# A change to a kernel

A Trainium2 kernel in raw Bass. Each change is traced through the code before it is run; then its result is given, and at the end why.

## The inputs

From the reference program:

~~~python
kernel_name = 'mk_xattn_ffn_d1_seqx_r2_9b4629'
~~~

The reference program's inputs, by name, type and shape:

~~~text
x: float32 [8, 1024, 512]
ctx_768: float32 [8, 64, 384]
L0_xattn_Wq: float32 [512, 512]
L0_xattn_Wk: float32 [384, 512]
L0_xattn_Wv: float32 [384, 512]
L0_xattn_Wo: float32 [512, 512]
L0_xattn_bo: float32 [512]
L0_ffn_w_gate: float32 [2048, 512]
L0_ffn_w_up: float32 [2048, 512]
L0_ffn_w_down: float32 [512, 2048]
~~~

## The kernel

This version passes the check below.

~~~python
from contextlib import ExitStack
import concourse.bass as bass
from concourse import mybir
P = 128
D = 512
F = 2048
NB = 8
LC = 64
CD = 384
NT = 64
TPB = NT // NB
EPS = 1e-5
L = 6
R = 11
ALU = mybir.AluOpType
ACT = mybir.ActivationFunctionType
AX_X = mybir.AxisListType.X
F32 = mybir.dt.float32
F16 = mybir.dt.float16
BF16 = mybir.dt.bfloat16
I16 = mybir.dt.int16
I32 = mybir.dt.int32
RABS = bass.bass_isa.ReduceOp.absmax
def xattn_ffn(nc, x, ctx_768, Wq, Wk, Wv, Wo, bo, w_gate, w_up, w_down, out):
    x_t = x.rearrange("b (t p) d -> (b t) p d", p=P)
    out_t = out.rearrange("b (t p) d -> (b t) p d", p=P)
    ctx_v = ctx_768.rearrange("b l d -> (b l) d").rearrange("(a p) d -> p a d", p=P)
    wk_v = Wk.rearrange("(c p) n -> p c n", p=P)
    wv_v = Wv.rearrange("(c p) n -> p c n", p=P)
    wq_v = Wq.rearrange("(c p) n -> p c n", p=P)
    wo_v = Wo.rearrange("(c p) n -> p c n", p=P)
    wg_v = w_gate.rearrange("(c o p) k -> c p o k", c=4, p=P)
    wu_v = w_up.rearrange("(c o p) k -> c p o k", c=4, p=P)
    wd_v = w_down.rearrange("(c p) f -> c p f", p=P)
    with ExitStack() as ctx:
        def sb(name, shape, dt):
            return ctx.enter_context(nc.sbuf_tensor(name, shape, dt))
        def sem(name):
            return ctx.enter_context(nc.semaphore(name))
        wgT = sb("wgT", [P, 16, 4, P], BF16)
        wW = sb("wW", [P, 8192], F32)
        wuT = wW[:, 0:4096].bitcast(BF16).rearrange("p (o k f) -> p o k f", o=16, k=4)
        wdT = wW[:, 4096:8192].bitcast(BF16).rearrange("p (c d) -> p c d", c=16)
        ctx_sb = wW[:, 4096:5632].rearrange("p (a d) -> p a d", a=4)
        wk_sb = wW[:, 6144:7680].rearrange("p (c n) -> p c n", c=3)
        raw_up = wW[:, :].rearrange("p (c n) -> p c n", c=4)
        FF = sb("FF", [P, 10240], F32)
        raw_f = FF[:, 0:8192].rearrange("p (c n) -> p c n", c=4)
        q16w = [FF[:, 8192 + 1024 * n:9216 + 1024 * n].bitcast(I16) for n in range(2)]
        h = FF[:, 0:4096].rearrange("p (s n) -> p s n", s=2)
        q16h = FF[:, 4096:5120].bitcast(I16)
        qbh = FF[:, 5120:6144].bitcast(BF16)
        hT = FF[:, 6144:8192].bitcast(BF16).rearrange("p (s c t) -> p s c t", s=2, c=16)
        xc2 = FF[:, 8192:8704]
        q16x = FF[:, 8704:8960].bitcast(I16)
        qbx = FF[:, 8960:9216].bitcast(BF16)
        qxT = FF[:, 9216:9728].bitcast(BF16).rearrange("p (s k t) -> p s k t", s=2, k=4)
        MV = sb("MV", [P, 8192], F32)
        wq_sb = MV[:, 4096:6144].rearrange("p (c n) -> p c n", c=4)
        wv_sb = MV[:, 6144:7680].rearrange("p (c n) -> p c n", c=3)
        def part(b, k):
            o = 4096 * (b % 2) + 1024 * k
            return MV[:, o:o + 1024].bitcast(F16).rearrange("p (c n) -> p c n", c=4)
        AT = sb("AT", [P, 1536], F32)
        ctxT = AT[:, :].rearrange("p (c r) -> p c r", c=3)
        E = AT[:, 0:1024].rearrange("p (s n) -> p s n", s=2)
        phl = AT[:, 1024:1536].bitcast(F16).rearrange("p (s n) -> p s n", s=2)
        phl_row = AT[:, 1024:1536].bitcast(F16)
        kT = sb("kT", [P, 4, D], F32)
        vT = sb("vT", [P, 4, D], F32)
        kbd = sb("kbd", [P, 4, P], F32)
        vbd = sb("vbd", [P, 4, P], F32)
        wo_sb = sb("wo_sb", [P, 4, D], F32)
        wqT = sb("wqT", [P, 4, D], F32)
        bo_sb = sb("bo_sb", [P, D], F32)
        ident = sb("ident", [P, P], F32)
        ones = sb("ones", [P, P], F32)
        xr = sb("xr", [P, R, D], F32)
        xn = sb("xn", [P, D], F32)
        xhl = sb("xhl", [P, 2, D], F16)
        xT = sb("xT", [P, 2, 8, P], F16)
        pT = sb("pT", [P, 2, 8, P], F16)
        dump = pT[:, :, :, :].rearrange("p s c t -> p (s c t)")
        bns = sb("bns", [P, 2, 2, 6], F32)
        mv1 = sb("mv1", [P, NT, 2], F32)
        mv2 = sb("mv2", [P, NT, 2], F32)
        ve1 = sb("ve1", [P, NT], F32)
        ve2 = sb("ve2", [P, NT], F32)
        rs1 = sb("rs1", [P, NT], F32)
        rs2 = sb("rs2", [P, NT], F32)
        mx = sb("mx", [P, 2, 8], F32)
        den = sb("den", [P, 2, 2, 8], F32)
        rd = sb("rd", [P, 2, 8], F32)
        am = sb("am", [P, 2, NT], F32)
        hm = sb("hm", [P, 4], F32)
        t1 = sb("t1", [P, NT], F32)
        r1 = sb("r1", [P, NT], F32)
        c1 = sb("c1", [P, NT], F32)
        sg = sb("sg", [P, NT], F32)
        su = sb("su", [P, NT], F32)
        t2 = sb("t2", [P, NT], F32)
        r2 = sb("r2", [P, NT], F32)
        c2 = sb("c2", [P, NT], F32)
        sd = sb("sd", [P, NT], F32)
        wsum = sb("wsum", [P, 3, 4], F32)
        wst = sb("wst", [P, 3, 4], F32)
        mxq = sb("mxq", [P, 2, 4, NB], F32)
        mxw = sb("mxw", [P, 2, 1 + NB], F32)
        mxa = sb("mxa", [P, 2, 1 + NB], F32)
        e2 = sb("e2", [P, 2, NB], F32)
        inv = sb("inv", [P, 2, NB], F32)
        fwd = sb("fwd", [P, 2, NB], F32)
        bck = sb("bck", [P, 2, NB], F32)
        half = sb("half", [P, 1], F32)
        PS = [ctx.enter_context(nc.psum_tensor(f"ps{n}", [P, 512], F32)) for n in range(8)]
        G, U = PS[0:2], PS[2:4]
        pS, pA, pY, pX = PS[4], PS[5], PS[6], PS[7]
        l_ctx = sem("l_ctx")
        l_wk = sem("l_wk")
        l_wv = sem("l_wv")
        l_wq = sem("l_wq")
        l_wo = sem("l_wo")
        l_bo = sem("l_bo")
        l_w = [[sem(f"l_w{m}{c}") for c in range(4)] for m in range(3)]
        l_x = [sem(f"l_x{r}") for r in range(R)]
        o_y = [sem(f"o_y{r}") for r in range(R)]
        t_w = [[sem(f"t_w{m}{c}") for c in range(4)] for m in range(3)]
        t_x = [sem(f"t_x{n}") for n in range(2)]
        t_p = [sem(f"t_p{n}") for n in range(2)]
        t_q = [sem(f"t_q{n}") for n in range(2)]
        t_h = [sem(f"t_h{n}") for n in range(2)]
        p_set = sem("p_set")
        a_set = sem("a_set")
        v_set = sem("v_set")
        g_id = sem("g_id")
        g_c = sem("g_c")
        v_kb = sem("v_kb")
        v_vb = sem("v_vb")
        p_X = sem("p_X")
        v_mx = sem("v_mx")
        v_mw = sem("v_mw")
        g_mx = sem("g_mx")
        v_ch = sem("v_ch")
        v_sc = sem("v_sc")
        a_hi = sem("a_hi")
        v_lo = sem("v_lo")
        v_ws = sem("v_ws")
        a_ws = sem("a_ws")
        p_ws = sem("p_ws")
        v_wc = sem("v_wc")
        a_wq = sem("a_wq")
        v_wn = sem("v_wn")
        v_st1 = sem("v_st1")
        g_ve1 = sem("g_ve1")
        g_rs1 = sem("g_rs1")
        v_xn = sem("v_xn")
        a_xh = sem("a_xh")
        g_xl = sem("g_xl")
        g_xb = sem("g_xb")
        p_S = sem("p_S")
        v_sub = sem("v_sub")
        a_exp = sem("a_exp")
        v_rd = sem("v_rd")
        g_pn = sem("g_pn")
        a_ph = sem("a_ph")
        g_pl = sem("g_pl")
        p_A = sem("p_A")
        v_x1 = sem("v_x1")
        v_st2 = sem("v_st2")
        g_ve2 = sem("g_ve2")
        g_rs2 = sem("g_rs2")
        v_c1 = sem("v_c1")
        a_qx = sem("a_qx")
        v_qx = sem("v_qx")
        p_g = sem("p_g")
        p_u = sem("p_u")
        a_si = sem("a_si")
        v_h = sem("v_h")
        v_c2 = sem("v_c2")
        a_qh = sem("a_qh")
        v_qh = sem("v_qh")
        p_Y = sem("p_Y")
        v_y = sem("v_y")
        FIRST, LAST = -L - 1, NT + 1
        AHEAD = L - 2
        T0, PRE, STEP = 80.0, 7.0, 17.0
        def at(s, f):
            return T0 + (STEP if s >= 0 else PRE) * (s + f)
        def norm_at(s, f, name):
            t = s + L + 1
            if t == 0:
                return FIRST_T[name]
            return at(s - 1 if t <= AHEAD else s, f)
        def run(work):
            for _, _, piece in sorted((when, n, piece) for n, (when, piece) in enumerate(work)):
                piece()
        def jit_at(b, r):
            if b == 1:
                return at(r // 2 - 2, r % 2 * .5)
            return at(TPB * (b - 1) - L + r, 0)
        SETUP = 15
        SET_T = [5, 6, 7, 8.5, 13.7, 16.3, 18.8, 21.4, 21.9, 22.4, 22.9, 23.4, 26, 28.5, 31.1]
        SET_E = [5.8, 6.7, 7.5, 13.7, 16.3, 18.9, 21.4, 21.9, 22.4, 22.8, 23.2, 26, 28.5, 31, 33.5]
        RND_T = [35, 36, 37, 38, 42, 42.5, 43, 43.5]
        MAX_T = [22.6, 39.5]
        MAXW_T = [9.5, 12.8]
        ABS_T = [[16.5, 19.5, 22.5, 25], [27.5, 30, 39, 39.2], [47, 51, 55, 59]]
        ABS_ACT = [[1, 3], [3], []]
        MEAN_T = [25.9, 41.5, 61.5]
        TERN_T = [[27, 29, 31, 38.8], [42.5, 44.5, 46.5, 48.5], [62.5, 64.5, 66.5, 68.5]]
        FIRST_T = {"stats": 12.0, "rstd": 12.2, "norm": 12.9, "hi": 13.0, "lo": 14.0}
        raws = [raw_f, raw_up, raw_f]
        xr_row = xr[:, :, :].rearrange("p r d -> p (r d)")
        def nat(m, c):
            if m == 0:
                return xr_row[:, 1536 + 1024 * c:2560 + 1024 * c].bitcast(BF16)
            src = wW if m == 1 else FF
            return src[:, 2048 * c + 1024:2048 * c + 2048].bitcast(BF16)
        def sums_done(eng, m):
            eng.wait_ge(v_ws, sum(4 - len(ABS_ACT[n]) for n in range(m + 1)))
            eng.wait_ge(a_ws, sum(len(ABS_ACT[n]) for n in range(m + 1)))
        def setup_dst(r):
            if r < 3:
                return ctxT[:, r, :]
            if r < 7:
                return kT[:, r - 3, :]
            if r < 11:
                return wqT[:, r - 7, :]
            return vT[:, r - 11, :]
        def setup_done(eng, r):
            eng.wait_ge(a_set, r // 2 + 1)
            if r >= 1:
                eng.wait_ge(v_set, (r - 1) // 2 + 1)
        FIRST_BANKS = [pS, pA, pX, PS[3], PS[0], PS[1], PS[2], PS[3]]
        def bank_of(n):
            return FIRST_BANKS[n] if n < 8 else pX
        block = ctx.enter_context(nc.Block())
        @block.sync
        def _(eng):
            work = []
            def load_x(t):
                r = t % R
                if t >= R:
                    eng.wait_ge(o_y[r], 16 * (t // R))
                elif t >= 3:
                    eng.wait_ge(t_w[0][(t - 3) // 2], 16)
                eng.dma_start(xr[:, r, :], x_t[t]).then_inc(l_x[r], 16)
            def load_gate(c):
                eng.dma_start(raw_f[:, c, :].rearrange("p (o k) -> p o k", o=4), wg_v[c]).then_inc(l_w[0][c], 16)
            def load_up(c):
                if c >= 2:
                    eng.wait_ge(p_set, 3 if c == 2 else 7)
                eng.dma_start(raw_up[:, c, :].rearrange("p (o k) -> p o k", o=4), wu_v[c]).then_inc(l_w[1][c], 16)
            def turn_w(m, c):
                eng.wait_ge(v_wn, 4 * m + c + 1)
                if m == 0:
                    dst = wgT[:, 4 * c:4 * c + 4, :, :].rearrange("p o k f -> p (o k) f")
                elif m == 1:
                    if c in (1, 3):
                        eng.wait_ge(t_w[1][c // 2], 16)
                    dst = wuT[:, 4 * c:4 * c + 4, :, :].rearrange("p o k f -> p (o k) f")
                else:
                    if c == 0:
                        eng.wait_ge(t_w[1][2], 16)
                        eng.wait_ge(t_w[1][3], 16)
                    dst = wdT[:, :, c * P:(c + 1) * P]
                eng.dma_start_transpose(dst, nat(m, c)).then_inc(t_w[m][c], 16)
            def store_y(t):
                eng.wait_ge(v_y, t + 1)
                eng.dma_start(out_t[t], xr[:, t % R, :]).then_inc(o_y[t % R], 16)
            def turn_h(t):
                eng.wait_ge(v_qh, t + 1)
                if t >= 2:
                    eng.wait_ge(p_Y, t - 1)
                eng.dma_start_transpose(hT[:, t % 2, :, :], qbh).then_inc(t_h[t % 2], 16)
            def turn_x(t):
                eng.wait_ge(a_xh, t + 1)
                eng.wait_ge(g_xl, t + 1)
                if t >= 2:
                    eng.wait_ge(p_S, t - 1)
                eng.dma_start_transpose(xT[:, t % 2, :, :], xhl[:, :, :].rearrange("p a n -> p (a n)")).then_inc(t_x[t % 2], 16)
            def turn_q(t):
                eng.wait_ge(v_qx, t + 1)
                if t >= 2:
                    eng.wait_ge(p_u, 4 * (t - 1))
                eng.dma_start_transpose(qxT[:, t % 2, :, :], qbx).then_inc(t_q[t % 2], 16)
            def turn_p(t):
                eng.wait_ge(a_ph, t + 1)
                eng.wait_ge(g_pl, t + 1)
                if t == 0:
                    eng.wait_ge(a_ws, sum(len(cs) for cs in ABS_ACT))
                if t >= 2:
                    eng.wait_ge(p_A, t - 1)
                eng.dma_start_transpose(pT[:, t % 2, :, :], phl_row).then_inc(t_p[t % 2], 16)
            def setup_loads():
                eng.dma_start(ctx_sb, ctx_v).then_inc(l_ctx, 16)
                eng.dma_start(wk_sb, wk_v).then_inc(l_wk, 16)
                eng.dma_start(wq_sb, wq_v).then_inc(l_wq, 16)
                load_x(0)
                eng.dma_start(wo_sb[:, :, :], wo_v).then_inc(l_wo, 16)
                eng.dma_start(bo_sb[:, :], bo.rearrange("(a n) -> a n", a=1).to_broadcast([P, D])).then_inc(l_bo, 16)
                for c in range(4):
                    load_gate(c)
                eng.dma_start(wv_sb, wv_v).then_inc(l_wv, 16)
                load_up(0)
                load_up(1)
                load_x(1)
                turn_x(0)
                load_up(2)
                load_up(3)
                load_x(2)
            work.append((0.0, setup_loads))
            for m in range(3):
                for c in range(4):
                    work.append((TERN_T[m][c] + 3, lambda m=m, c=c: turn_w(m, c)))
            for s in range(FIRST, LAST + 1):
                i, j = s, s + L
                if 0 <= i - 2 < NT:
                    work.append((at(s, .05), lambda t=i - 2: store_y(t)))
                if 3 <= j + 3 < NT:
                    work.append((at(s - 1 if j < 4 else s, .07), lambda t=j + 3: load_x(t)))
                if 0 <= i - 1 < NT:
                    work.append((at(s, .2), lambda t=i - 1: turn_h(t)))
                if 1 <= j + 1 < NT:
                    work.append((at(s, -.15 if j + 1 <= AHEAD else .45), lambda t=j + 1: turn_x(t)))
                if 0 <= i + 1 < NT:
                    work.append((at(s, .72), lambda t=i + 1: turn_q(t)))
                if 0 <= j < NT:
                    work.append((at(s, .8), lambda t=j: turn_p(t)))
            run(work)
            for r in range(R):
                eng.wait_ge(o_y[r], 16 * ((NT - 1 - r) // R + 1))
        @block.gpsimd
        def _(eng):
            work = []
            def constants():
                eng.memset(ident[:, :], 0.0).then_inc(g_id, 1)
                eng.memset(half[:, :], -0.5).then_inc(g_c, 1)
                eng.wait_ge(g_id, 1)
                eng.affine_select(out=ident[:, :], in_=ident[:, :], compare_op=ALU.not_equal, fill=1.0,
                                  base=0, pattern=[[-1, P]], channel_multiplier=1).then_inc(g_id, 1)
                eng.memset(ones[:, :], 1.0).then_inc(g_c, 1)
                eng.memset(kbd[:, :, :], 0.0).then_inc(g_c, 1)
                eng.memset(vbd[:, :, :], 0.0).then_inc(g_c, 1)
                eng.wait_ge(g_c, 4)
            def all_max(m):
                eng.wait_ge(v_mw, m + 1)
                eng.wait_ge(v_mx, m + 1)
                eng.partition_all_reduce(mxa[:, m, :], mxw[:, m, :], P, RABS).then_inc(g_mx, 1)
            def rstd(t, k):
                mv, ve, rs, done, mid, end = ((mv1, ve1, rs1, v_st1, g_ve1, g_rs1),
                                              (mv2, ve2, rs2, v_st2, g_ve2, g_rs2))[k]
                eng.wait_ge(done, t + 1)
                eng.tensor_scalar(ve[:, t:t + 1], mv[:, t, 1:2], EPS, None, ALU.add).then_inc(mid, 1)
                eng.wait_ge(mid, t + 1)
                eng.tensor_tensor(rs[:, t:t + 1], ve[:, t:t + 1], half[:, :], ALU.pow).then_inc(end, 1)
            def x_lo(t):
                eng.wait_ge(a_xh, t + 1)
                if t >= 1:
                    eng.wait_ge(t_x[(t - 1) % 2], 16 * ((t - 1) // 2 + 1))
                eng.tensor_tensor(xhl[:, 1, :], xn[:, :], xhl[:, 0, :], ALU.subtract).then_inc(g_xl, 1)
                if t == 0:
                    eng.wait_ge(l_bo, 16)
                eng.tensor_tensor(xr[:, t % R, :], xr[:, t % R, :], bo_sb[:, :], ALU.add).then_inc(g_xb, 1)
            def p_norm(j):
                eng.wait_ge(a_exp, j + 1)
                eng.wait_ge(v_rd, j + 1)
                Ej = E[:, j % 2, :].rearrange("p (h l) -> p h l", h=8)
                eng.tensor_tensor(Ej, Ej, rd[:, j % 2, :].unsqueeze(2).to_broadcast([P, 8, LC]),
                                  ALU.mult).then_inc(g_pn, 1)
                eng.wait_ge(g_pn, j + 1)
                eng.wait_ge(a_ph, j + 1)
                if j >= 1:
                    eng.wait_ge(t_p[(j - 1) % 2], 16 * ((j - 1) // 2 + 1))
                eng.tensor_tensor(phl[:, 1, :], E[:, j % 2, :], phl[:, 0, :], ALU.subtract).then_inc(g_pl, 1)
            work.append((0.0, constants))
            work.append((MAX_T[0], lambda: all_max(0)))
            work.append((MAX_T[1], lambda: all_max(1)))
            for s in range(FIRST, LAST + 1):
                i, j = s, s + L
                if 0 <= j + 1 < NT:
                    work.append((norm_at(s, .1, "rstd"), lambda t=j + 1: rstd(t, 0)))
                if 0 <= i + 1 < NT:
                    work.append((at(s, .12), lambda t=i + 1: rstd(t, 1)))
                if 0 <= j + 1 < NT:
                    work.append((norm_at(s, .4, "lo"), lambda t=j + 1: x_lo(t)))
                if 0 <= j < NT:
                    work.append((at(s, .7), lambda t=j: p_norm(t)))
            run(work)
        @block.scalar
        def _(eng):
            work = []
            def evac(r):
                eng.wait_ge(p_set, r + 1)
                eng.activation(setup_dst(r), PS[r % 4][:, :], ACT.Copy).then_inc(a_set, 1)
            def hi(b, r):
                n = 8 * b + r
                eng.wait_ge(p_X, n + 1)
                eng.wait_ge(v_sc, r // 4 + 1)
                if b == 1 and r % 4 == 0:
                    setup_done(eng, SETUP - 1)
                    eng.wait_ge(g_mx, 1)
                if b >= 2 and r % 4 == 0:
                    eng.wait_ge((p_S, p_A)[r // 4], TPB * (b - 1))
                eng.activation(part(b, 2 * (r // 4))[:, r % 4, :], bank_of(n)[:, :], ACT.Copy,
                               scale=fwd[:, r // 4, b:b + 1]).then_inc(a_hi, 1)
            def abs_sum(m, c):
                n = sum(len(cs) for cs in ABS_ACT[:m]) + ABS_ACT[m].index(c)
                eng.wait_ge(l_w[m][c], 16)
                if n >= 1:
                    eng.wait_ge(a_ws, n)
                eng.activation(dump, raws[m][:, c, :], ACT.Abs, accum_out=wsum[:, m, c:c + 1]).then_inc(a_ws, 1)
            def tern(m, c):
                n = 4 * m + c
                if c == 0:
                    eng.wait_ge(v_wc, m + 1)
                eng.wait_ge(l_w[m][c], 16)
                if n >= 2:
                    eng.wait_ge(v_wn, n - 1)
                eng.activation(q16w[n % 2], raws[m][:, c, :], ACT.Copy, scale=wst[:, m, 2:3]).then_inc(a_wq, 1)
                if m == 0:
                    eng.wait_ge(a_wq, n + 1)
                    eng.dma_start(raw_f[:, c, :], wd_v[c]).then_inc(l_w[2][c], 16)
            def silu(i, f):
                n = 4 * i + f
                eng.wait_ge(p_g, n + 1)
                if n == 0:
                    for c in range(4):
                        eng.wait_ge(t_w[2][c], 16)
                if f == 0 and i >= 2:
                    eng.wait_ge(a_qh, i - 1)
                eng.activation(h[:, i % 2, f * 512:(f + 1) * 512], G[n % 2][:, :], ACT.Silu,
                               scale=sg[:, i:i + 1]).then_inc(a_si, 1)
            def quant_h(t):
                eng.wait_ge(v_c2, t + 1)
                if t >= 1:
                    eng.wait_ge(v_qh, t)
                eng.activation(q16h, h[:, t % 2, :], ACT.Copy, scale=c2[:, t:t + 1]).then_inc(a_qh, 1)
            def x_hi(t):
                eng.wait_ge(v_xn, t + 1)
                if t >= 1:
                    eng.wait_ge(t_x[(t - 1) % 2], 16 * ((t - 1) // 2 + 1))
                eng.activation(xhl[:, 0, :], xn[:, :], ACT.Copy).then_inc(a_xh, 1)
            def expo(j):
                eng.wait_ge(v_sub, j + 1)
                eng.activation(E[:, j % 2, :], E[:, j % 2, :], ACT.Exp,
                               scale=bck[:, 0, j // TPB:j // TPB + 1]).then_inc(a_exp, 1)
            def p_hi(j):
                eng.wait_ge(g_pn, j + 1)
                if j >= 1:
                    eng.wait_ge(t_p[(j - 1) % 2], 16 * ((j - 1) // 2 + 1))
                eng.activation(phl[:, 0, :], E[:, j % 2, :], ACT.Copy).then_inc(a_ph, 1)
            def quant_x(t):
                eng.wait_ge(v_c1, t + 1)
                if t >= 1:
                    eng.wait_ge(v_qx, t)
                eng.activation(q16x, xc2, ACT.Copy, scale=c1[:, t:t + 1]).then_inc(a_qx, 1)
            for r in range(0, SETUP, 2):
                work.append((SET_E[r], lambda r=r: evac(r)))
            for r in range(8):
                work.append((RND_T[r] + .6, lambda r=r: hi(0, r)))
            for m in range(3):
                for c in range(4):
                    if c in ABS_ACT[m]:
                        work.append((ABS_T[m][c], lambda m=m, c=c: abs_sum(m, c)))
                    work.append((TERN_T[m][c], lambda m=m, c=c: tern(m, c)))
            for b in range(1, NB):
                for r in range(8):
                    work.append((jit_at(b, r) + 7.14, lambda b=b, r=r: hi(b, r)))
            for s in range(FIRST, LAST + 1):
                i, j = s, s + L
                if 0 <= i - 1 < NT:
                    work.append((at(s, .02), lambda t=i - 1: quant_h(t)))
                if 0 <= i < NT:
                    for f, w in enumerate((.1, .4, .6, .9)):
                        work.append((at(s, w), lambda i=i, f=f: silu(i, f)))
                if 0 <= j + 1 < NT:
                    work.append((norm_at(s, .35, "hi"), lambda t=j + 1: x_hi(t)))
                if 0 <= j < NT:
                    work.append((at(s, .5), lambda t=j: expo(t)))
                    work.append((at(s, .72), lambda t=j: p_hi(t)))
                if 0 <= i + 1 < NT:
                    work.append((at(s, .62), lambda t=i + 1: quant_x(t)))
            run(work)
        @block.vector
        def _(eng):
            work = []
            ch = [0]
            def link(ins):
                ch[0] += 1
                ins.then_inc(v_ch, 1)
                eng.wait_ge(v_ch, ch[0])
            def evac(r):
                eng.wait_ge(p_set, r + 1)
                eng.tensor_copy(setup_dst(r), PS[r % 4][:, :]).then_inc(v_set, 1)
            def max_w(m):
                eng.wait_ge((l_wq, l_wo)[m], 16)
                src = (wq_sb, wo_sb[:, :, :])[m]
                eng.tensor_reduce(mxw[:, m, 0:1], src.rearrange("p c n -> p (c n)"), AX_X, ALU.max,
                                  apply_absolute_value=True).then_inc(v_mw, 1)
            def max_c(m, q):
                setup_done(eng, (3, 11)[m] + q)
                ins = eng.tensor_reduce(mxq[:, m, q, :], (kT, vT)[m][:, q, :].rearrange("p (b l) -> p b l", b=NB), AX_X,
                                        ALU.max, apply_absolute_value=True)
                link(ins)
                if q == 3:
                    eng.tensor_reduce(mxw[:, m, 1:1 + NB], mxq[:, m, :, :].rearrange("p q b -> p b q"), AX_X,
                                      ALU.max).then_inc(v_mx, 1)
            def scales(m):
                back = (2.0 ** -11, 2.0 ** -23)[m]
                eng.wait_ge(g_mx, m + 1)
                link(eng.tensor_scalar(e2[:, m, :], mxa[:, m, 1:1 + NB], mxa[:, m, 0:1], None, ALU.mult))
                link(eng.tensor_scalar(e2[:, m, :].bitcast(I32), e2[:, m, :].bitcast(I32), 0x7F800000, None,
                                       ALU.bitwise_and))
                link(eng.tensor_scalar(e2[:, m, :], e2[:, m, :], 2.0 ** -90, 2.0 ** 90, ALU.max, ALU.min))
                link(eng.reciprocal(inv[:, m, :], e2[:, m, :]))
                link(eng.tensor_scalar(bck[:, m, :], e2[:, m, :], back, None, ALU.mult))
                eng.tensor_scalar(fwd[:, m, :], inv[:, m, :], 2.0 ** 8, None, ALU.mult).then_inc(v_sc, 1)
            def lo(b, r):
                n = 8 * b + r
                eng.wait_ge(a_hi, n + 1)
                k = 2 * (r // 4)
                eng.scalar_tensor_tensor(out=part(b, k + 1)[:, r % 4, :], in0=bank_of(n)[:, :],
                                         scalar=fwd[:, r // 4, b:b + 1], in1=part(b, k)[:, r % 4, :],
                                         op0=ALU.mult, op1=ALU.subtract).then_inc(v_lo, 1)
            def block_diag(b, m):
                dst, src, done = ((kbd, kT, v_kb), (vbd, vT, v_vb))[m]
                if b == 0:
                    setup_done(eng, (6, 14)[m])
                    eng.wait_ge(g_c, 4)
                else:
                    eng.wait_ge(p_X, 8 * (b - 1) + 4 * m + 4)
                for z in (0, 64):
                    eng.tensor_copy(dst[z:z + 64, :, z:z + 64], src[z:z + 64, :, b * LC:(b + 1) * LC]).then_inc(done, 1)
            def abs_sum(m, c):
                eng.wait_ge(l_w[m][c], 16)
                eng.tensor_reduce(wsum[:, m, c:c + 1], raws[m][:, c, :], AX_X, ALU.add,
                                  apply_absolute_value=True).then_inc(v_ws, 1)
            def mean(m):
                eng.wait_ge(p_ws, m + 1)
                link(eng.tensor_reduce(wst[:, m, 0:1], pY[:, 4 * m:4 * m + 4], AX_X, ALU.add))
                link(eng.tensor_scalar(wst[:, m, 1:2], wst[:, m, 0:1], 1.0 / (F * D), EPS, ALU.mult, ALU.max))
                link(eng.reciprocal(wst[:, m, 2:3], wst[:, m, 1:2]))
                eng.tensor_scalar(wst[:, m, 3:4], wst[:, m, 1:2], 1.0 / 127.0, None, ALU.mult).then_inc(v_wc, 1)
            def clip(m, c):
                eng.wait_ge(a_wq, 4 * m + c + 1)
                eng.tensor_scalar(nat(m, c), q16w[c % 2], 1.0, -1.0, ALU.min, ALU.max).then_inc(v_wn, 1)
            def stats(t, k):
                mv, done = ((mv1, v_st1), (mv2, v_st2))[k]
                if k == 0:
                    eng.wait_ge(l_x[t % R], 16 * (t // R + 1))
                else:
                    eng.wait_ge(v_x1, t + 1)
                link(eng.bn_stats(bns[:, k, t % 2, :], xr[:, t % R, :]))
                eng.bn_aggr(mv[:, t, :], bns[:, k, t % 2, :]).then_inc(done, 1)
            def final(t):
                eng.wait_ge(p_Y, t + 1)
                eng.scalar_tensor_tensor(out=xr[:, t % R, :], in0=pY[:, :], scalar=sd[:, t:t + 1],
                                         in1=xr[:, t % R, :], op0=ALU.mult, op1=ALU.add).then_inc(v_y, 1)
            def mult(i, f):
                n = 4 * i + f
                hh = h[:, i % 2, f * 512:(f + 1) * 512]
                eng.wait_ge(a_si, n + 1)
                eng.wait_ge(p_u, n + 1)
                eng.tensor_tensor(hh, hh, U[n % 2][:, :], ALU.mult).then_inc(v_h, 1)
            def h_part(i, f):
                eng.wait_ge(v_h, 4 * i + f + 1)
                ins = eng.tensor_reduce(hm[:, f:f + 1], h[:, i % 2, f * 512:(f + 1) * 512], AX_X, ALU.max,
                                        apply_absolute_value=True)
                if f == 3:
                    link(ins)
            def h_max(i):
                h_part(i, 3)
                link(eng.tensor_reduce(am[:, 1, i:i + 1], hm[:, :], AX_X, ALU.max))
                link(eng.tensor_scalar(t2[:, i:i + 1], am[:, 1, i:i + 1], su[:, i:i + 1], EPS, ALU.mult, ALU.max))
                link(eng.reciprocal(r2[:, i:i + 1], t2[:, i:i + 1]))
                link(eng.tensor_scalar(sd[:, i:i + 1], t2[:, i:i + 1], wst[:, 2, 3:4], None, ALU.mult))
                eng.tensor_scalar(c2[:, i:i + 1], r2[:, i:i + 1], su[:, i:i + 1], 127.0, ALU.mult,
                                  ALU.mult).then_inc(v_c2, 1)
            def copy_h(t):
                eng.wait_ge(a_qh, t + 1)
                if t >= 1:
                    eng.wait_ge(t_h[(t - 1) % 2], 16 * ((t - 1) // 2 + 1))
                eng.tensor_copy(qbh, q16h).then_inc(v_qh, 1)
            def x_norm(t):
                eng.wait_ge(g_rs1, t + 1)
                eng.wait_ge(a_xh, t)
                eng.wait_ge(g_xl, t)
                eng.tensor_scalar(xn[:, :], xr[:, t % R, :], mv1[:, t, 0:1], rs1[:, t:t + 1],
                                  ALU.subtract, ALU.mult).then_inc(v_xn, 1)
            def s_max(j):
                S3 = pS[:, :].rearrange("p (h l) -> p h l", h=8)
                Ej = E[:, j % 2, :].rearrange("p (h l) -> p h l", h=8)
                eng.wait_ge(p_S, j + 1)
                link(eng.tensor_reduce(mx[:, j % 2, :], S3, AX_X, ALU.max))
                if j >= 2:
                    eng.wait_ge(g_pl, j - 1)
                    eng.wait_ge(a_ph, j - 1)
                eng.tensor_tensor(Ej, S3, mx[:, j % 2, :].unsqueeze(2).to_broadcast([P, 8, LC]),
                                  ALU.subtract).then_inc(v_sub, 1)
            def e_sum(j):
                Ej = E[:, j % 2, :].rearrange("p (h l) -> p h l", h=8)
                eng.wait_ge(a_exp, j + 1)
                link(eng.tensor_reduce(den[:, j % 2, 0, :], Ej, AX_X, ALU.add))
                link(eng.tensor_scalar(den[:, j % 2, 1, :], den[:, j % 2, 0, :], 2.0 ** -15, None, ALU.mult))
                if j >= 2:
                    eng.wait_ge(g_pn, j - 1)
                eng.reciprocal(rd[:, j % 2, :], den[:, j % 2, 1, :]).then_inc(v_rd, 1)
            def x_scale(t):
                eng.wait_ge(v_st2, t + 1)
                if t >= 1:
                    eng.wait_ge(a_qx, t)
                else:
                    eng.wait_ge(v_wn, 12)
                link(eng.tensor_scalar(xc2, xr[:, t % R, :], mv2[:, t, 0:1], None, ALU.subtract))
                link(eng.tensor_reduce(am[:, 0, t:t + 1], xc2, AX_X, ALU.max, apply_absolute_value=True))
                eng.wait_ge(g_rs2, t + 1)
                link(eng.tensor_scalar(t1[:, t:t + 1], am[:, 0, t:t + 1], rs2[:, t:t + 1], EPS, ALU.mult, ALU.max))
                link(eng.reciprocal(r1[:, t:t + 1], t1[:, t:t + 1]))
                eng.wait_ge(v_wc, 3)
                eng.tensor_scalar(sg[:, t:t + 1], t1[:, t:t + 1], wst[:, 0, 3:4], None, ALU.mult)
                eng.tensor_scalar(su[:, t:t + 1], t1[:, t:t + 1], wst[:, 1, 3:4], None, ALU.mult)
                eng.tensor_scalar(c1[:, t:t + 1], r1[:, t:t + 1], rs2[:, t:t + 1], 127.0, ALU.mult,
                                  ALU.mult).then_inc(v_c1, 1)
            def copy_x(t):
                eng.wait_ge(a_qx, t + 1)
                if t >= 1:
                    eng.wait_ge(t_q[(t - 1) % 2], 16 * ((t - 1) // 2 + 1))
                eng.tensor_copy(qbx, q16x).then_inc(v_qx, 1)
            def add_x(t):
                eng.wait_ge(p_A, t + 1)
                eng.wait_ge(g_xb, t + 1)
                eng.scalar_tensor_tensor(out=xr[:, t % R, :], in0=pA[:, :],
                                         scalar=bck[:, 1, t // TPB:t // TPB + 1], in1=xr[:, t % R, :],
                                         op0=ALU.mult, op1=ALU.add).then_inc(v_x1, 1)
            for r in range(1, SETUP, 2):
                work.append((SET_E[r], lambda r=r: evac(r)))
            for m in range(2):
                work.append((MAXW_T[m], lambda m=m: max_w(m)))
                for q in range(4):
                    work.append((SET_E[(3, 11)[m] + q] + .7, lambda m=m, q=q: max_c(m, q)))
                work.append((MAX_T[m] + 1.4, lambda m=m: scales(m)))
                work.append((MAX_T[m] - .3, lambda m=m: block_diag(0, m)))
            for r in range(8):
                work.append((RND_T[r] + .8, lambda r=r: lo(0, r)))
            for m in range(3):
                for c in range(4):
                    if c not in ABS_ACT[m]:
                        work.append((ABS_T[m][c], lambda m=m, c=c: abs_sum(m, c)))
                    work.append((TERN_T[m][c] + 2, lambda m=m, c=c: clip(m, c)))
                work.append((MEAN_T[m] + .5, lambda m=m: mean(m)))
            for b in range(1, NB):
                work.append((jit_at(b, 0) - 0.6, lambda b=b: block_diag(b, 0)))
                work.append((jit_at(b, 3) + 7.5, lambda b=b: block_diag(b, 1)))
                for r in range(8):
                    work.append((jit_at(b, r) + 7.99, lambda b=b, r=r: lo(b, r)))
            for s in range(FIRST, LAST + 1):
                i, j = s, s + L
                if 0 <= i - 2 < NT:
                    work.append((at(s, .02), lambda t=i - 2: final(t)))
                if 0 <= j + 1 < NT:
                    work.append((norm_at(s, .05, "stats"), lambda t=j + 1: stats(t, 0)))
                if 0 <= i + 1 < NT:
                    work.append((at(s, .1), lambda t=i + 1: stats(t, 1)))
                if 0 <= i - 1 < NT:
                    work.append((at(s, .2), lambda t=i - 1: copy_h(t)))
                if 0 <= j + 1 < NT:
                    work.append((norm_at(s, .3, "norm"), lambda t=j + 1: x_norm(t)))
                if 0 <= j < NT:
                    work.append((at(s, .4), lambda t=j: s_max(t)))
                    work.append((at(s, .6), lambda t=j: e_sum(t)))
                if 0 <= i + 1 < NT:
                    work.append((at(s, .5), lambda t=i + 1: x_scale(t)))
                    work.append((at(s, .7), lambda t=i + 1: copy_x(t)))
                if 0 <= j - 1 < NT:
                    work.append((at(s, .8), lambda t=j - 1: add_x(t)))
                if 0 <= i < NT:
                    for f, w in enumerate((.15, .45, .65, .94)):
                        work.append((at(s, w), lambda i=i, f=f: mult(i, f)))
                        if f < 3:
                            work.append((at(s, w + .06), lambda i=i, f=f: h_part(i, f)))
                    work.append((at(s, .95), lambda i=i: h_max(i)))
            run(work)
        @block.tensor
        def _(eng):
            work = []
            def setup(r):
                if r == 0:
                    eng.wait_ge(g_id, 2)
                if r >= 4:
                    setup_done(eng, r - 4)
                bank = PS[r % 4]
                if r < 3:
                    if r == 0:
                        eng.wait_ge(l_ctx, 16)
                    for a in range(4):
                        mm = eng.transpose(bank[:, a * P:(a + 1) * P], ctx_sb[:, a, r * P:(r + 1) * P], ident[:, :])
                elif 7 <= r < 11:
                    if r == 7:
                        eng.wait_ge(l_wq, 16)
                    for a in range(4):
                        mm = eng.transpose(bank[:, a * P:(a + 1) * P], wq_sb[:, a, (r - 7) * P:(r - 6) * P],
                                           ident[:, :])
                else:
                    q, w, got = (r - 3, wk_sb, l_wk) if r < 7 else (r - 11, wv_sb, l_wv)
                    setup_done(eng, 2)
                    if q == 0:
                        eng.wait_ge(got, 16)
                    for a in range(3):
                        mm = eng.matmul(bank[:, :], w[:, a, q * P:(q + 1) * P], ctxT[:, a, :],
                                        start=(a == 0), stop=(a == 2))
                mm.then_inc(p_set, 1)
            def round_X(b, r):
                n = 8 * b + r
                bank = bank_of(n)
                if r < 4:
                    eng.wait_ge(v_kb, 2 * b + 2)
                else:
                    eng.wait_ge(v_vb, 2 * b + 2)
                if n in (0, 3, 4):
                    setup_done(eng, {0: 10, 3: 11, 4: SETUP - 1}[n])
                if n == 7:
                    eng.wait_ge(v_lo, 4)
                if n >= 8:
                    eng.wait_ge(v_lo, n)
                if r < 4:
                    for q in range(4):
                        mm = eng.matmul(bank[:, q * P:(q + 1) * P], wqT[:, q, r * P:(r + 1) * P], kbd[:, q, :],
                                        start=True, stop=True)
                else:
                    if n == 4:
                        eng.wait_ge(l_wo, 16)
                    mm = eng.matmul(bank[:, :], vbd[:, r - 4, :], wo_sb[:, r - 4, :], start=True, stop=True)
                mm.then_inc(p_X, 1)
            def three(bank, T, hi, lo):
                for k in range(4):
                    eng.matmul(bank[:, :], T[:, k, :], hi[:, k, :], start=(k == 0), stop=False)
                    eng.matmul(bank[:, :], T[:, k, :], lo[:, k, :], start=False, stop=False)
                for k in range(4):
                    mm = eng.matmul(bank[:, :], T[:, 4 + k, :], hi[:, k, :], start=False, stop=(k == 3))
                return mm
            def scores(j):
                b = j // TPB
                eng.wait_ge(t_x[j % 2], 16 * (j // 2 + 1))
                if j % TPB == 0:
                    eng.wait_ge(v_lo, 8 * b + 4)
                if j >= 1:
                    eng.wait_ge(v_sub, j)
                three(pS, xT[:, j % 2, :, :], part(b, 0), part(b, 1)).then_inc(p_S, 1)
            def attend(j):
                b = j // TPB
                eng.wait_ge(t_p[j % 2], 16 * (j // 2 + 1))
                if j % TPB == 0:
                    eng.wait_ge(v_lo, 8 * b + 8)
                if j >= 1:
                    eng.wait_ge(v_x1, j)
                three(pA, pT[:, j % 2, :, :], part(b, 2), part(b, 3)).then_inc(p_A, 1)
            def total(m):
                sums_done(eng, m)
                if m == 0:
                    eng.wait_ge(g_c, 4)
                eng.matmul(pY[:, 4 * m:4 * m + 4], ones[:, :], wsum[:, m, :], start=True, stop=True).then_inc(p_ws, 1)
            def gate_up(i, f):
                n = 4 * i + f
                if f == 0:
                    eng.wait_ge(t_q[i % 2], 16 * (i // 2 + 1))
                if n == 0:
                    setup_done(eng, SETUP - 1)
                if i == 0:
                    eng.wait_ge(t_w[0][f], 16)
                    eng.wait_ge(t_w[1][f], 16)
                for w, bank, free, done in ((wgT, G, a_si, p_g), (wuT, U, v_h, p_u)):
                    if n >= 2:
                        eng.wait_ge(free, n - 1)
                    for k in range(4):
                        mm = eng.matmul(bank[n % 2][:, :].rearrange("p (o f) -> p o f", o=4), qxT[:, i % 2, k, :],
                                        w[:, 4 * f:4 * f + 4, k, :], start=(k == 0), stop=(k == 3))
                    mm.then_inc(done, 1)
            def down(i):
                eng.wait_ge(t_h[i % 2], 16 * (i // 2 + 1))
                if i == 0:
                    for c in range(4):
                        eng.wait_ge(t_w[2][c], 16)
                    eng.wait_ge(v_wc, 3)
                else:
                    eng.wait_ge(v_y, i)
                for c in range(16):
                    mm = eng.matmul(pY[:, :], hT[:, i % 2, c, :], wdT[:, c, :], start=(c == 0), stop=(c == 15))
                mm.then_inc(p_Y, 1)
            for r in range(SETUP):
                work.append((SET_T[r], lambda r=r: setup(r)))
            for r in range(8):
                work.append((RND_T[r], lambda r=r: round_X(0, r)))
            for m in range(3):
                work.append((MEAN_T[m], lambda m=m: total(m)))
            for b in range(1, NB):
                for r in range(8):
                    work.append((jit_at(b, r) + 6.46, lambda b=b, r=r: round_X(b, r)))
            for s in range(FIRST, LAST + 1):
                i, j = s, s + L
                if 0 <= i < NT:
                    for f, w in enumerate((.1, .35, .5, .8)):
                        work.append((at(s, w), lambda i=i, f=f: gate_up(i, f)))
                if 0 <= j < NT:
                    work.append((at(s, .3), lambda t=j: scores(t)))
                if 0 <= j - 1 < NT:
                    work.append((at(s, .6), lambda t=j - 1: attend(t)))
                if 0 <= i - 1 < NT:
                    work.append((at(s, .95), lambda t=i - 1: down(t)))
            run(work)
_INS = ['x', 'ctx_768', 'L0_xattn_Wq', 'L0_xattn_Wk', 'L0_xattn_Wv', 'L0_xattn_Wo', 'L0_xattn_bo',
        'L0_ffn_w_gate', 'L0_ffn_w_up', 'L0_ffn_w_down']
def kernel(**inputs):
    import numpy as np
    import concourse.bacc as bacc
    from concourse.bass_utils import run_bass_kernel_spmd
    nc = bacc.Bacc("TRN2", target_bir_lowering=False, num_devices=1)
    arrays, args = {}, []
    for name in _INS:
        a = np.ascontiguousarray(inputs[name])
        arrays[f"in_{name}"] = a
        args.append(nc.dram_tensor(f"in_{name}", a.shape, mybir.dt.from_np(a.dtype), kind="ExternalInput").ap())
    args.append(nc.dram_tensor("out_0", (8, 1024, 512), F32, kind="ExternalOutput").ap())
    xattn_ffn(nc, *args)
    r = run_bass_kernel_spmd(nc, [arrays], core_ids=[0])
    return r.results[0]["out_0"]
~~~

## The check

Each version is built for the chip and then run in the instruction-level simulator with its race detector on. The run must end, and the outputs must be finite and agree with the reference within bounds. A version can fail by a data race, a semaphore race, a deadlock, NaN or inf, wrong values, a read of memory that it has not written, or a refusal by the build. The simulator fills memory that was never written with NaN and refuses most reads of bytes that still belong to an earlier tile.

## Change 1, to the kernel above

~~~diff
--- before.py
+++ after.py
@@ -62,7 +62,6 @@
             o = 4096 * (b % 2) + 1024 * k
             return MV[:, o:o + 1024].bitcast(F16).rearrange("p (c n) -> p c n", c=4)
         AT = sb("AT", [P, 1536], F32)
-        ctxT = AT[:, :].rearrange("p (c r) -> p c r", c=3)
         E = AT[:, 0:1024].rearrange("p (s n) -> p s n", s=2)
         phl = AT[:, 1024:1536].bitcast(F16).rearrange("p (s n) -> p s n", s=2)
         phl_row = AT[:, 1024:1536].bitcast(F16)
@@ -76,6 +75,7 @@
         ident = sb("ident", [P, P], F32)
         ones = sb("ones", [P, P], F32)
         xr = sb("xr", [P, R, D], F32)
+        ctxT = xr[:, 4:7, :]
         xn = sb("xn", [P, D], F32)
         xhl = sb("xhl", [P, 2, D], F16)
         xT = sb("xT", [P, 2, 8, P], F16)
@@ -183,7 +183,7 @@
         v_y = sem("v_y")
         FIRST, LAST = -L - 1, NT + 1
         AHEAD = L - 2
-        T0, PRE, STEP = 80.0, 7.0, 17.0
+        T0, PRE, STEP = 78.0, 7.4, 17.0
         def at(s, f):
             return T0 + (STEP if s >= 0 else PRE) * (s + f)
         def norm_at(s, f, name):
@@ -199,20 +199,25 @@
                 return at(r // 2 - 2, r % 2 * .5)
             return at(TPB * (b - 1) - L + r, 0)
         SETUP = 15
-        SET_T = [5, 6, 7, 8.5, 13.7, 16.3, 18.8, 21.4, 21.9, 22.4, 22.9, 23.4, 26, 28.5, 31.1]
-        SET_E = [5.8, 6.7, 7.5, 13.7, 16.3, 18.9, 21.4, 21.9, 22.4, 22.8, 23.2, 26, 28.5, 31, 33.5]
-        RND_T = [35, 36, 37, 38, 42, 42.5, 43, 43.5]
-        MAX_T = [22.6, 39.5]
+        SET_T = [5, 6, 7, 8.5, 13.7, 16.3, 18.8, 21.4, 21.9, 22.4, 22.9, 23.4, 30, 36.5, 37]
+        SET_E = [5.8, 6.7, 7.5, 13.7, 16.3, 18.9, 21.4, 21.9, 22.4, 22.8, 23.2, 30.7, 33.3, 38.7, 41.2]
+        RND_T = [23.0, 23.1, 23.2, 23.3, 43, 43.1, 43.2, 43.3]
+        RNDV_T = [28, 28.1, 28.2, 28.3, 43.7, 43.8, 43.9, 44]
+        MAX_T = [22.6, 42]
+        LOAD_T = {3: 36, 4: 42, 5: 46, 6: 50}
         MAXW_T = [9.5, 12.8]
-        ABS_T = [[16.5, 19.5, 22.5, 25], [27.5, 30, 39, 39.2], [47, 51, 55, 59]]
+        ABS_T = [[16.5, 19.5, 22.5, 25], [31.5, 34, 38, 40.5], [48, 51, 54, 58]]
         ABS_ACT = [[1, 3], [3], []]
-        MEAN_T = [25.9, 41.5, 61.5]
-        TERN_T = [[27, 29, 31, 38.8], [42.5, 44.5, 46.5, 48.5], [62.5, 64.5, 66.5, 68.5]]
+        TOTAL_T = [23.35, 42.2, 60]
+        MEAN_T = [27.9, 42.6, 60.5]
+        TERN_T = [[28.7, 30.7, 32.7, 38.8], [43.2, 45.2, 47.2, 49.2], [61.5, 63.5, 65.5, 67.5]]
         FIRST_T = {"stats": 12.0, "rstd": 12.2, "norm": 12.9, "hi": 13.0, "lo": 14.0}
         raws = [raw_f, raw_up, raw_f]
         xr_row = xr[:, :, :].rearrange("p r d -> p (r d)")
         def nat(m, c):
             if m == 0:
+                if c < 2:
+                    return wgT[:, 12 - 4 * c:16 - 4 * c, :, :].rearrange("p o k f -> p (o k f)")
                 return xr_row[:, 1536 + 1024 * c:2560 + 1024 * c].bitcast(BF16)
             src = wW if m == 1 else FF
             return src[:, 2048 * c + 1024:2048 * c + 2048].bitcast(BF16)
@@ -231,7 +236,10 @@
             eng.wait_ge(a_set, r // 2 + 1)
             if r >= 1:
                 eng.wait_ge(v_set, (r - 1) // 2 + 1)
-        FIRST_BANKS = [pS, pA, pX, PS[3], PS[0], PS[1], PS[2], PS[3]]
+        FIRST_BANKS = [pS, pA, pX, pY, PS[0], PS[1], PS[2], pX]
+        pT_w = PS[3]
+        def set_bank(r):
+            return PS[r % 4] if r < 11 else PS[(r - 11) % 3]
         def bank_of(n):
             return FIRST_BANKS[n] if n < 8 else pX
         block = ctx.enter_context(nc.Block())
@@ -242,7 +250,9 @@
                 r = t % R
                 if t >= R:
                     eng.wait_ge(o_y[r], 16 * (t // R))
-                elif t >= 3:
+                elif 4 <= t < 7:
+                    eng.wait_ge(p_set, SETUP)
+                elif t >= 7:
                     eng.wait_ge(t_w[0][(t - 3) // 2], 16)
                 eng.dma_start(xr[:, r, :], x_t[t]).then_inc(l_x[r], 16)
             def load_gate(c):
@@ -254,6 +264,8 @@
             def turn_w(m, c):
                 eng.wait_ge(v_wn, 4 * m + c + 1)
                 if m == 0:
+                    if c >= 2:
+                        eng.wait_ge(t_w[0][3 - c], 16)
                     dst = wgT[:, 4 * c:4 * c + 4, :, :].rearrange("p o k f -> p (o k) f")
                 elif m == 1:
                     if c in (1, 3):
@@ -299,12 +311,12 @@
                 load_x(0)
                 eng.dma_start(wo_sb[:, :, :], wo_v).then_inc(l_wo, 16)
                 eng.dma_start(bo_sb[:, :], bo.rearrange("(a n) -> a n", a=1).to_broadcast([P, D])).then_inc(l_bo, 16)
+                load_x(1)
                 for c in range(4):
                     load_gate(c)
                 eng.dma_start(wv_sb, wv_v).then_inc(l_wv, 16)
                 load_up(0)
                 load_up(1)
-                load_x(1)
                 turn_x(0)
                 load_up(2)
                 load_up(3)
@@ -318,7 +330,7 @@
                 if 0 <= i - 2 < NT:
                     work.append((at(s, .05), lambda t=i - 2: store_y(t)))
                 if 3 <= j + 3 < NT:
-                    work.append((at(s - 1 if j < 4 else s, .07), lambda t=j + 3: load_x(t)))
+                    work.append((LOAD_T[j + 3] if j + 3 in LOAD_T else at(s, .07), lambda t=j + 3: load_x(t)))
                 if 0 <= i - 1 < NT:
                     work.append((at(s, .2), lambda t=i - 1: turn_h(t)))
                 if 1 <= j + 1 < NT:
@@ -392,7 +404,7 @@
             work = []
             def evac(r):
                 eng.wait_ge(p_set, r + 1)
-                eng.activation(setup_dst(r), PS[r % 4][:, :], ACT.Copy).then_inc(a_set, 1)
+                eng.activation(setup_dst(r), set_bank(r)[:, :], ACT.Copy).then_inc(a_set, 1)
             def hi(b, r):
                 n = 8 * b + r
                 eng.wait_ge(p_X, n + 1)
@@ -458,7 +470,7 @@
             for r in range(0, SETUP, 2):
                 work.append((SET_E[r], lambda r=r: evac(r)))
             for r in range(8):
-                work.append((RND_T[r] + .6, lambda r=r: hi(0, r)))
+                work.append((RNDV_T[r], lambda r=r: hi(0, r)))
             for m in range(3):
                 for c in range(4):
                     if c in ABS_ACT[m]:
@@ -492,7 +504,7 @@
                 eng.wait_ge(v_ch, ch[0])
             def evac(r):
                 eng.wait_ge(p_set, r + 1)
-                eng.tensor_copy(setup_dst(r), PS[r % 4][:, :]).then_inc(v_set, 1)
+                eng.tensor_copy(setup_dst(r), set_bank(r)[:, :]).then_inc(v_set, 1)
             def max_w(m):
                 eng.wait_ge((l_wq, l_wo)[m], 16)
                 src = (wq_sb, wo_sb[:, :, :])[m]
@@ -538,7 +550,7 @@
                                   apply_absolute_value=True).then_inc(v_ws, 1)
             def mean(m):
                 eng.wait_ge(p_ws, m + 1)
-                link(eng.tensor_reduce(wst[:, m, 0:1], pY[:, 4 * m:4 * m + 4], AX_X, ALU.add))
+                link(eng.tensor_reduce(wst[:, m, 0:1], pT_w[:, 4 * m:4 * m + 4], AX_X, ALU.add))
                 link(eng.tensor_scalar(wst[:, m, 1:2], wst[:, m, 0:1], 1.0 / (F * D), EPS, ALU.mult, ALU.max))
                 link(eng.reciprocal(wst[:, m, 2:3], wst[:, m, 1:2]))
                 eng.tensor_scalar(wst[:, m, 3:4], wst[:, m, 1:2], 1.0 / 127.0, None, ALU.mult).then_inc(v_wc, 1)
@@ -642,13 +654,13 @@
                 work.append((MAX_T[m] + 1.4, lambda m=m: scales(m)))
                 work.append((MAX_T[m] - .3, lambda m=m: block_diag(0, m)))
             for r in range(8):
-                work.append((RND_T[r] + .8, lambda r=r: lo(0, r)))
+                work.append((RNDV_T[r] + .1, lambda r=r: lo(0, r)))
             for m in range(3):
                 for c in range(4):
                     if c not in ABS_ACT[m]:
                         work.append((ABS_T[m][c], lambda m=m, c=c: abs_sum(m, c)))
                     work.append((TERN_T[m][c] + 2, lambda m=m, c=c: clip(m, c)))
-                work.append((MEAN_T[m] + .5, lambda m=m: mean(m)))
+                work.append((MEAN_T[m], lambda m=m: mean(m)))
             for b in range(1, NB):
                 work.append((jit_at(b, 0) - 0.6, lambda b=b: block_diag(b, 0)))
                 work.append((jit_at(b, 3) + 7.5, lambda b=b: block_diag(b, 1)))
@@ -688,8 +700,8 @@
                 if r == 0:
                     eng.wait_ge(g_id, 2)
                 if r >= 4:
-                    setup_done(eng, r - 4)
-                bank = PS[r % 4]
+                    setup_done(eng, r - 4 if r < 11 else r - 3)
+                bank = set_bank(r)
                 if r < 3:
                     if r == 0:
                         eng.wait_ge(l_ctx, 16)
@@ -717,8 +729,8 @@
                     eng.wait_ge(v_kb, 2 * b + 2)
                 else:
                     eng.wait_ge(v_vb, 2 * b + 2)
-                if n in (0, 3, 4):
-                    setup_done(eng, {0: 10, 3: 11, 4: SETUP - 1}[n])
+                if n in (0, 4):
+                    setup_done(eng, 10 if n == 0 else SETUP - 1)
                 if n == 7:
                     eng.wait_ge(v_lo, 4)
                 if n >= 8:
@@ -759,7 +771,8 @@
                 sums_done(eng, m)
                 if m == 0:
                     eng.wait_ge(g_c, 4)
-                eng.matmul(pY[:, 4 * m:4 * m + 4], ones[:, :], wsum[:, m, :], start=True, stop=True).then_inc(p_ws, 1)
+                    setup_done(eng, 10)
+                eng.matmul(pT_w[:, 4 * m:4 * m + 4], ones[:, :], wsum[:, m, :], start=True, stop=True).then_inc(p_ws, 1)
             def gate_up(i, f):
                 n = 4 * i + f
                 if f == 0:
@@ -792,7 +805,7 @@
             for r in range(8):
                 work.append((RND_T[r], lambda r=r: round_X(0, r)))
             for m in range(3):
-                work.append((MEAN_T[m], lambda m=m: total(m)))
+                work.append((TOTAL_T[m], lambda m=m: total(m)))
             for b in range(1, NB):
                 for r in range(8):
                     work.append((jit_at(b, r) + 6.46, lambda b=b, r=r: round_X(b, r)))
~~~

### Trace

1. Hunks in order.
 - `ctxT` moves from `AT` to `xr[:, 4:7, :]`.
 - `T0, PRE` become 78.0 and 7.4. Setup, round, abs, mean and tern times change, and `RNDV_T`, `LOAD_T` and `TOTAL_T` are new.
 - `nat(0, c)` for c<2 becomes `wgT` o-rows 12:16 and 8:12.
 - `FIRST_BANKS` is now pS, pA, pX, pY, PS0, PS1, PS2, pX. `pT_w` is PS3, and `set_bank` uses PS0..2 for r>=11.
 - `load_x` waits `p_set` 15 for t=4..6 and `t_w[0]` for 7..10; t=3 has no wait.
 - `turn_w(0, c>=2)` waits `t_w[0][3-c]`.
 - `load_x(1)` is issued earlier.
 - Evacs use `set_bank`; hi/lo(0,·) use `RNDV_T`.
 - `mean`/`total` use PS3, and total(0) adds `setup_done(eng, 10)`.
 - `setup` waits r-3 for r>=11; `round_X` drops the n==3 wait.

2. Names and shapes. `ctxT` is now defined after `xr`; its shape [P,3,512] equals the old one. `wgT[:, 12:16]` flattened is 4*4*128 = 2048 bf16, the width of `q16w` and of the old `nat`. No tensor is added, so SBUF use is unchanged. `E` and `phl` in `AT` are each written by `s_max`, `p_hi` and `p_norm` before any read.

3. Does anything hit `ctxT` bytes while setup still reads them? They are `xr_row` 2048..3583, slots 4, 5, 6. `nat(0,2)` is 3584..4607 (slots 7, 8) and `nat(0,3)` is 4608..5631 (slots 9, 10). Slot 3 holds neither, so load_x(3) needs no wait. Slots 4..6 are overwritten by loads behind `eng.wait_ge(p_set, SETUP)`, and the last PE reader is setup(14), the fifteenth increment. The writers are evac 0..2, and readers wait `setup_done(eng, 2)`. Loads 7, 8 wait (t-3)//2 = 2 and 9, 10 wait 3, matching `nat`.

4. `wgT` as staging. turn_w(0,0): source rows 12:16, destination 0:4. turn_w(0,1): source 8:12, destination 4:8. turn_w(0,2) writes 8:12 and waits `t_w[0][1]`; turn_w(0,3) writes 12:16 and waits `t_w[0][0]`. Each wait names exactly the transpose that reads those rows. Since the Trainium skill says two DMAs on one engine are not ordered, these full-16 waits are what is required. All transposes stay on the sync queue. `gate_up(0, f)` still waits `t_w[0][f]`.

5. Setup banks. r=11 uses PS0, last used by r=8: waits setup_done(8). r=12 uses PS1 after r=9: waits 9. r=13 uses PS2 after 10: waits 10. r=14 uses PS0 after 11: waits 11. In `setup_done(10)`, `a_set`>=6 and `v_set`>=5 cover r=0..10. PS3's last setup use is r=7, so total(0) with `setup_done(eng, 10)` follows that evacuation.

6. Later uses of PS3. total(1) needs `v_ws`>=5, whose fifth increment is vector abs_sum(1,2) at 38, after mean(0) at 27.9; that mean's read is linked. total(2) needs `v_ws`>=9, after mean(1) at 42.6 (abs from 48). U[1] is PS3 too: could gate_up n=1 meet mean(2)? It follows `t_q[0]`, from copy_x(0), from quant_x(0), from x_scale(0), which waits `v_wc` 3, the end of mean(2). Ordered.

7. Round banks. n=0..3 go to pS, pA, pX, pY, all unused so far. n=4 waits `setup_done` 14 before PS0, and n=5, 6 (PS1, PS2) follow on PE. n=7 reuses pX from n=2 and waits `v_lo` 4, while lo waits `a_hi`. n=8 waits `v_lo` 8. scores(0) writes pS after `v_lo` 4, attend(0) writes pA after `v_lo` 8, and down(0) writes pY far later on PE. Gate banks PS0..2 follow attend(0), which required `v_lo` 8. Dropping the n==3 wait loses nothing, since it guarded PS3.

8. Can the new order form a cycle near 23? PE: setup10 at 22.9, rounds 23.0..23.3, total(0) 23.35, setup11 23.4. The rounds need block_diag(0,0) (vector 22.3, setup 6) and evac 10 (scalar 23.2, needs setup10, already issued). total(0) needs scalar abs(0,3) at 25; everything earlier on scalar is evacs to 10, x_hi(0) and abs(0,1). None needs setup11. Vector before that has scales(0) at 24, needing pool all_max(0) at 22.6. No cycle.

9. Around 28. Vector mean(0) 27.9 needs total(0). Scalar hi(0,0..3) 28..28.3 needs `v_sc` 1 and `p_X`; vector lo 28.1..28.4. tern(0,0) 28.7 needs `v_wc` 1; x_norm(1) is 28.42 and x_hi(1) 28.79. Sync: turn_w(0,0) 31.7 after clip 30.7, turn_x(1) 32.49, turn_w(0,1) 33.7 after clip 32.7, turn_w(0,2) 35.7 after clip 34.7. All advance.

10. Around 36..42. PE scores(0) is at 78-7.4*5.7 = 35.82, before setup 13 (36.5); it needs `t_x[0]` and `v_lo` 4, both earlier. s_max(0) 36.56, expo(0) 37.3, e_sum(0) 38.04, p_hi(0) 38.63, p_norm(0) 38.78 chain forward. Sync turn_p(0) at 39.52 waits `a_ws` 3, produced by scalar abs(1,3) at 40.5. Does scalar before 40.5 need a later sync item? tern(0,3) at 38.8 needs `v_wn` 2; x_hi(2) at 36.19 needs `t_x[1]`, turned at 32.49; evac 12 needs setup12. No. turn_x(2) at 39.89 comes next and x_hi(3) at 43.59 uses it. turn_w(0,3) is 41.8 after clip 40.8. load_x(4) at 42 needs setup14, PE 37, itself needing evac 11 only.

11. Around 41..47. Scalar evac14 41.2, vector block_diag(0,1) 41.7, max_c(1,3) 41.9, pool all_max(1) 42, PE total(1) 42.2, mean(1) 42.6, round 43.., scores(1) 43.22 (needs `v_sub` 1), scales(1) 43.4, hi(0,4) 43.7, lo(0,4) 43.8. s_max(1) 43.96 falls between the los and needs only scores(1). PE n=7 at 43.3 needs `v_lo` 4. attend(0) 45.44 needs lo(0,7) 44.1. add_x(0) is 46.9. Pool rstd(3) 41.74 needs stats(3) 41.37, hence load_x(3), which sync issues at 36 ahead of turn_p(0).

12. Middle and tail. stats(4) at 48.77 follows load_x(4); load 5 at 46 and load 6 at 50 precede stats 63.57 and 70.97. abs(2,·) ends at 58, total(2) 60, mean(2) 60.5, tern(2,0) 61.5, last clip 69.5, x_scale(0) 74.3 with `v_wn` 12. block_diag(1,0) 62.6 waits `p_X` 4; round_X(1,0) is at 69.66. Steady state (b>=2, last tile 63) uses unchanged waits with slots t%11 and `o_y`.

13. Weighing. No unordered pair, cycle or changed arithmetic appears; semaphores keep their single incrementing order. The riskiest new access is the transpose into `wgT` rows 8:16 over staged weights, closed by `eng.wait_ge(t_w[0][3 - c], 16)`; next is loading over `ctxT`, closed by `eng.wait_ge(p_set, SETUP)`. The forecast is a pass.

Verdict before the run: it passes the check (chance of passing: 91 in 100).

### Result

The version passed the check.

## Why change 1 passed

A near version failed with a data race:

~~~text
RaceCondition: Single-core race (core 0)
WRITE(AT) without proper synchronization with prior op READ(AT) which is PE instruction #79, but this WRITE is only synchronized with PE instructions through #75.
Prior Instruction I-9866 :  PE Matmult wait:S[v_set]>=1 out=[dt.float32@ps0_set:[[512, 128], [1, 512]]] in=[dt.float32@AT_set:[[1536, 128], [1, 512]], dt.float32@MV_set+6528:[[8192, 128], [1, 128]]] start_tensor_calc=True stop_tensor_calc=False tile_size=(128, 128) tile_position=(0, 0) 
[cut]
~~~

From that version to this one:

~~~diff
--- before.py
+++ after.py
@@ -63,5 +63,4 @@
             return MV[:, o:o + 1024].bitcast(F16).rearrange("p (c n) -> p c n", c=4)
         AT = sb("AT", [P, 1536], F32)
-        ctxT = AT[:, :].rearrange("p (c r) -> p c r", c=3)
         E = AT[:, 0:1024].rearrange("p (s n) -> p s n", s=2)
         phl = AT[:, 1024:1536].bitcast(F16).rearrange("p (s n) -> p s n", s=2)
@@ -77,4 +76,5 @@
         ones = sb("ones", [P, P], F32)
         xr = sb("xr", [P, R, D], F32)
+        ctxT = xr[:, 4:7, :]
         xn = sb("xn", [P, D], F32)
         xhl = sb("xhl", [P, 2, D], F16)
@@ -251,4 +251,6 @@
                 if t >= R:
                     eng.wait_ge(o_y[r], 16 * (t // R))
+                elif 4 <= t < 7:
+                    eng.wait_ge(p_set, SETUP)
                 elif t >= 7:
                     eng.wait_ge(t_w[0][(t - 3) // 2], 16)
~~~

The danger is that score work starts before the V projection finishes. `scores(0)` is placed at 35.82, ahead of `setup(13)` at 36.5 and `setup(14)` at 37, which still read `ctxT`. `s_max(0)` waits only `p_S` 1, so its write to `E` is not ordered after those reads.

In the near version `ctxT` and `E` share `AT`. The message's read is of `AT` at offset 0, with `MV_set+6528` = 6144 + 3·128 and output `ps0`. That is `setup(14)`, q=3, a=0, whose operand `ctxT[:, 0, :]` covers the same 512 columns as `E[:, 0, :]`. The writer is not named; `s_max(0)` is likely. "Only synchronized … through #75" fits the end of `scores(0)`, with three `setup(13)` matmuls before #79.

Here `ctxT = xr[:, 4:7, :]` removes that overlap. The new bytes are next overwritten by `load_x(4)` to `load_x(6)`, which wait `eng.wait_ge(p_set, SETUP)`. The fifteenth increment is on the last matmul of `setup(14)`, the last `ctxT` reader. The rule comes from the code and the message: a write by another engine must wait on a count raised after the last reader. In the kernel before the change, `setup(14)` at 31.1 preceded `scores(0)` on PE, so `p_S` covered it.

On a chip. No chip run of this version is shown, and a pass in the simulator leaves that open.

The trace in hindsight. Step 3 decided it: it found the last `ctxT` reader and the `p_set` wait that covers loads 4 to 6. Step 10 placed `scores(0)` before `setup(13)` but did not say that this order is why `ctxT` had to leave `AT`; step 2 checked only that `AT` is written before it is read.

Step 10 is false at "p_hi(0) 38.63": 78 − 7.4·5.28 is 38.93, after `p_norm(0)` at 38.78. They are on different engines, so the chain still advances. The other times recount correctly.

The pass settles, for the simulator, the doubts about deadlock near 23, 28 and 42, the `wgT` staging and the shared bank PS3.

To carry over. When a schedule change lets a later phase start before setup ends, list every buffer aliased between the two phases, and check that each overwrite waits on a count raised after the last setup read, not on one that used to follow it by queue order.
